# A change to a kernel

A Trainium2 kernel in raw Bass. Each change is traced through the code before it is run; then its result is given, and at the end why.

## The inputs

The reference program's inputs, by name, type and shape:

~~~text
L0_attn_x: float32 [4, 1024, 128]
L0_attn_conv_w: float32 [3, 128]
L0_attn_W_bc: float32 [128, 32]
L0_attn_b_bc: float32 [32]
L0_attn_W_dt: float32 [128, 8]
L0_attn_b_dt: float32 [8]
L0_attn_W_dtp: float32 [8, 128]
L0_attn_b_dtp: float32 [128]
L0_attn_A_log: float32 [128, 16]
L0_attn_Dcoeff: float32 [128]
L0_ffn_w_gate: float32 [352, 128]
L0_ffn_w_up: float32 [352, 128]
L0_ffn_w_down: float32 [128, 352]
~~~

## The kernel

This version passes the check below.

~~~python
import concourse.bass as bass
from concourse import mybir
from contextlib import ExitStack
fp32 = mybir.dt.float32
bf16 = mybir.dt.bfloat16
u16 = mybir.dt.uint16
ALU = mybir.AluOpType
ACT = mybir.ActivationFunctionType
AX = mybir.AxisListType
BATCH, LENGTH, D = 4, 1024, 128
N = 16
RANK = 8
INNER = 352
UNIT = 512
UNITS = BATCH * LENGTH // UNIT
TILES = UNIT // 128
E = 128 // N
GROUPS = D // E
QUAD = 32
QUADS = D // QUAD
PARTS = 3
STACK = PARTS * QUAD
BLOCK = 16
CHUNKS = [(0, 128), (128, 128), (256, 96)]
EPS = 1e-5
GROUP_OF = [(k % QUADS) * (GROUPS // QUADS) + k // QUADS for k in range(GROUPS)]
RESTACKS = PARTS * QUADS
DB = 4
PRODUCTS = 8
ODD_STATES = 4
EXPONENT, MAGIC = 0x7F80, 1.5 * 2.0 ** 22
TIE_DOWN = 1.0 - 2.0 ** -23
DVE_PREP, DVE_GATE, DVE_QUANT, DVE_DOWN = 1, 10, 6, 2
ACT_PREP = 1
POOL_NORM = 1
MULTIPLES = (2, 4, 6, 8, 10, 16, 2 * GROUPS, 2 * (2 + 4), 2 * DVE_GATE, 32 * RESTACKS)
def blocked(t):
    return t.rearrange("p (b k) -> p b k", k=BLOCK)
def spread_out(t):
    return t.rearrange("p (b a) -> p b a", a=1).broadcast_to([t.shape[0], t.shape[1], BLOCK])
FIRST_PAIR = 1
class Unit:
    def __init__(self, first, pair=None, multiples=None):
        self.first, self.pair, self.multiples = first, pair, multiples
    def at(self, each, more=0):
        if self.pair is None:
            return self.first * each + more
        return self.multiples[2 * each] + (self.first * each + more)
    def nth(self, each, more=0):
        if self.pair is None:
            return self.first // 2 * each + more
        return self.multiples[each] + (self.first // 2 * each + more)
    def beyond(self, n):
        return self.first + (0 if self.pair is None else 2 * FIRST_PAIR) >= n
def run(engine, step, multiples):
    def units(i, *loop):
        return [Unit(i + n, *loop) if loop or 0 <= i + n < UNITS else None for n in (1, 0, -1, -2, -3)]
    for i in range(-1, 2 * FIRST_PAIR + 1):
        step(*units(i), i % 2)
    with engine.Fori(FIRST_PAIR, UNITS // 2 - 1) as pair:
        of_pair = {m: engine.snap(pair * m) for m in multiples}
        step(*units(1, pair, of_pair), 1)
        step(*units(2, pair, of_pair), 0)
    for i in range(UNITS - 1, UNITS + 3):
        step(*units(i), i % 2)
def later(s, a, k, ahead, p):
    k += ahead
    unit, k, p = (s, k, p) if k < GROUPS else (a, k - GROUPS, 1 - p)
    return (unit, k, p) if unit is not None else None
class Order:
    def __init__(self, engine, semaphore, per_unit):
        self.engine, self.semaphore, self.per_unit = engine, semaphore, per_unit
        self.counted = None
    def unit(self, u):
        self.u, self.n = u, 0
    def mark(self, instruction):
        self.n += 1
        return instruction.then_inc(self.semaphore, 1)
    def need(self):
        self.engine.wait_ge(self.semaphore, self.u.at(self.per_unit, self.n))
def wait_apart(engine, register, met, semaphore, u, each, more):
    value = u.at(each, more)
    if u.pair is not None:
        engine.reg_mov(register, value)
        value = engine.snap(register)
    engine.wait_ge(met, 1)
    engine.wait_ge(semaphore, value)
def build(nc, x, conv_w, w_bc, b_bc, w_dt, b_dt, w_dtp, b_dtp, a_log, dcoeff, w_gate, w_up, w_down, out):
    x_tiles = x.rearrange("b (h q p) d -> (b h) p q d", p=128, q=TILES)
    out_tiles = out.rearrange("b (h q p) d -> (b h) p q d", p=128, q=TILES)
    x_rows = x.rearrange("b l d -> d (b l)")
    ctx = ExitStack()
    with ctx:
        ctx.enter_context(nc.allow_non_contiguous_dma(reason="small weights by column; one row of x per unit"))
        def sb(name, shape, dt=fp32):
            return ctx.enter_context(nc.sbuf_tensor(name, shape, dt))
        def pb(name, shape):
            return ctx.enter_context(nc.psum_tensor(name, shape, fp32))
        def sem(name):
            return ctx.enter_context(nc.semaphore(name))
        ident = sb("ident", [128, 128])
        spread = sb("spread", [STACK, GROUPS // QUADS, N, E], bf16)
        member = sb("member", [128, N, E])
        member_e = sb("member_e", [128, E])
        gather = sb("gather", [128, GROUPS // QUADS, QUAD])
        wbc = sb("wbc", [128, 2 * N])
        wbc_rep = sb("wbc_rep", [128, 2, N, E])
        bbc_rep = sb("bbc_rep", [128, 2])
        wdt_t = sb("wdt_t", [RANK, D])
        bdt = sb("bdt", [RANK, 1])
        wdtp = sb("wdtp", [RANK, D])
        bdtp = sb("bdtp", [D, 1])
        wz = sb("wz", [D, D])
        bz = sb("bz", [D, 1])
        alog = sb("alog", [128, GROUPS])
        aexp = sb("aexp", [128, GROUPS])
        aneg = sb("aneg", [128, GROUPS])
        taps = sb("taps", [128, 3])
        dskip = sb("dskip", [128, 1])
        dskip1 = sb("dskip1", [128, 1])
        tap_diag = sb("tap_diag", [128, 3, 128])
        skip_diag = sb("skip_diag", [128, 128])
        half = sb("half", [128, TILES])
        WCOLS = 2 * 3 * D + INNER
        gate_t = sb("gate_t", [128, INNER])
        up_t = sb("up_t", [128, INNER])
        down_t = sb("down_t", [128, 3, D])
        x_tok = [sb(f"x_tok{h}", [128, TILES, D]) for h in range(2)]
        x_feat = [sb(f"x_feat{h}", [128, UNIT + 2]) for h in range(2)]
        tanh_c = sb("tanh_c", [128, UNIT])
        u_feat = sb("u_feat", [128, UNIT])
        z_log = sb("z_log", [128, UNIT])
        z_relu = sb("z_relu", [128, UNIT])
        dtx = sb("dtx", [128, 2, UNIT])
        rest = sb("rest", [128, 2, UNIT])
        parts = sb("parts", [128, PARTS, 2, UNIT], bf16)
        stack = [sb(f"stack{h}", [STACK, QUADS, 2, UNIT], bf16) for h in range(2)]
        b_rep = [sb(f"b_rep{h}", [128, UNIT]) for h in range(2)]
        c_rep = [sb(f"c_rep{h}", [128, UNIT]) for h in range(2)]
        db = [sb(f"db{j}", [128, UNIT]) for j in range(DB)]
        states = [sb("states0", [128, GROUPS, UNIT]), sb("states1", [128, ODD_STATES, UNIT])]
        product = sb("product", [128, PRODUCTS, UNIT])
        r_feat = sb("r_feat", [128, UNIT])
        norm_bufs = [(sb(f"stats{n}", [128, TILES, 6]), sb(f"moments{n}", [128, TILES, 2]),
                      sb(f"var_eps{n}", [128, TILES]), sb(f"mean_neg{n}", [128, TILES]),
                      sb(f"rstd{n}", [128, TILES]), sb(f"shift{n}", [128, TILES])) for n in range(2)]
        x1 = [sb(f"x1_{h}", [128, TILES, D]) for h in range(2)]
        xq = sb("xq", [128, TILES, D])
        xq_t = sb("xq_t", [128, UNIT])
        gate_tanh = sb("gate_tanh", [128, 2, INNER])
        hidden = sb("hidden", [128, TILES, INNER])
        up = sb("up", [128, TILES, INNER])
        hq = sb("hq", [128, TILES, INNER])
        hq_t = sb("hq_t", [128, 3, UNIT])
        res2 = sb("res2", [128, TILES, D])
        y_all = sb("y_all", [128, UNITS, TILES * D])
        class Quant:
            def __init__(self, name, width):
                blocks = width // BLOCK
                self.amax, self.scale, self.recip, self.inv = (
                    sb(f"{name}_{what}", [128, blocks]) for what in ("amax", "scale", "recip", "inv"))
                self.norm, self.sum = (sb(f"{name}_{what}", [128, width]) for what in ("norm", "sum"))
                self.magic = sb(f"{name}_magic", [128, width], bf16)
        qx = Quant("qx", TILES * D)
        qh = Quant("qh", TILES * INNER)
        def flat(t):
            return t.rearrange("p q d -> p (q d)")
        wraw, wquant = flat(hidden[:])[:, 0:WCOLS], flat(hq[:])[:, 0:WCOLS]
        ps_decay = [pb(f"ps_decay{j}", [128, UNIT]) for j in range(2)]
        ps_dtx = [pb(f"ps_dtx{j}", [128, UNIT]) for j in range(2)]
        ps_y = pb("ps_y", [128, UNIT])
        ps_prep = pb("ps_prep", [128, UNIT])
        ps_f1 = pb("ps_f1", [128, 512])
        ps_f2 = pb("ps_f2", [128, 512])
        ps_gate = (ps_f1, ps_prep)
        vec_in = sem("vec_in")
        w_in = sem("w_in")
        masks = sem("masks")
        small = sem("small")
        decay_in = sem("decay_in")
        selectors = sem("selectors")
        z_weights = sem("z_weights")
        setup_order = sem("setup_order")
        wq_ready = sem("wq_ready")
        wt_ready = sem("wt_ready")
        wt_taken = sem("wt_taken")
        x_in = [sem(f"x_in{h}") for h in range(2)]
        halo_in = [sem(f"halo_in{h}") for h in range(2)]
        prep_mm = sem("prep_mm")
        prep_evac = sem("prep_evac")
        tanh_done = sem("tanh_done")
        u_done = sem("u_done")
        z_order = sem("z_order")
        z_evac = sem("z_evac")
        log_done = sem("log_done")
        prep_order = sem("prep_order")
        dtx_done = sem("dtx_done")
        part_done = sem("part_done")
        rest_done = sem("rest_done")
        low_part_done = sem("low_part_done")
        stacked = sem("stacked")
        dt_rep = sem("dt_rep")
        dtx_rep = sem("dtx_rep")
        decay_done = sem("decay_done")
        db_done = sem("db_done")
        scan_done = sem("scan_done")
        product_done = sem("product_done")
        sum_done = sem("sum_done")
        res_done = sem("res_done")
        gate_order = sem("gate_order")
        gate_mm = sem("gate_mm")
        var_done = [sem(f"var_done{n}") for n in range(2)]
        norm_order = [sem(f"norm_order{n}") for n in range(2)]
        shift_done = [sem(f"shift_done{n}") for n in range(2)]
        x1_done = sem("x1_done")
        x_code_done = sem("x_code_done")
        xq_done = sem("xq_done")
        xq_evac = sem("xq_evac")
        tanh_g_done = sem("tanh_g_done")
        silu_done = sem("silu_done")
        up_evac = sem("up_evac")
        hidden_done = sem("hidden_done")
        quant_order = sem("quant_order")
        h_inv_done = sem("h_inv_done")
        h_norm_done = sem("h_norm_done")
        h_code_done = sem("h_code_done")
        hq_done = sem("hq_done")
        down_mm = sem("down_mm")
        hq_evac = sem("hq_evac")
        down_order = sem("down_order")
        res2_done = sem("res2_done")
        y_done = sem("y_done")
        stored = sem("stored")
        block = ctx.enter_context(nc.Block())
        @block.sync
        def _(sp):
            def load(a, o):
                unit = sp.snap(a.at(1))
                if a.beyond(2):
                    sp.wait_ge(prep_mm, a.at(5, -2 * 5 + 1))
                sp.dma_start(x_tok[o][:], x_tiles[bass.ds(unit, 1)].rearrange("a p q d -> (a p) q d"))\
                  .then_inc(x_in[o], 16)
            def load_halo(a, o):
                row = sp.snap(a.at(UNIT, -1 if o else UNIT))
                if a.beyond(2):
                    sp.wait_ge(sum_done, a.at(GROUPS // QUADS, 1 - 2 * GROUPS // QUADS))
                halo = x_feat[1][:, 0:1] if o else x_feat[0][:, UNIT + 1:UNIT + 2]
                sp.dma_start(halo, x_rows[:, bass.ds(row, 1)]).then_inc(halo_in[o], 16)
            load(Unit(0), 0)
            for dst, src in (
                (taps[:], conv_w.rearrange("k d -> d k")), (wdt_t[:], w_dt.rearrange("d r -> r d")), (wdtp[:], w_dtp),
                (bdt[:], b_dt.rearrange("(p a) -> p a", a=1)),
                (bdtp[:], b_dtp.rearrange("(p a) -> p a", a=1)),
                (wbc[:], w_bc),
                (dskip[:], dcoeff.rearrange("(p a) -> p a", a=1)),
            ):
                sp.dma_start(dst, src).then_inc(vec_in, 16)
            for j, (start, rows) in enumerate(CHUNKS):
                for i, w in enumerate((w_gate, w_up)):
                    sp.dma_start(wraw[0:rows, (i * 3 + j) * D:(i * 3 + j + 1) * D],
                                 w[start:start + rows, :]).then_inc(w_in, 16)
            sp.dma_start(wraw[:, 6 * D:6 * D + INNER], w_down).then_inc(w_in, 16)
            def restack(a, o):
                for c in range(PARTS):
                    if c < 2:
                        sp.wait_ge(part_done, a.at(2, c + 1))
                    else:
                        sp.wait_ge(low_part_done, a.at(1, 1))
                    for q in range(QUADS):
                        sp.dma_start(stack[o][c * QUAD:(c + 1) * QUAD, q, :, :],
                                     parts[q * QUAD:(q + 1) * QUAD, c, :, :]).then_inc(stacked, 16)
            def step(a, s, f, g, h, p):
                if a is not None:
                    if a.beyond(1):
                        load(a, 1 - p)
                    load_halo(a, 1 - p)
                    restack(a, 1 - p)
                if h is not None:
                    unit = sp.snap(h.at(1))
                    sp.wait_ge(y_done, h.at(1, 1))
                    sp.dma_start(out_tiles[bass.ds(unit, 1)].rearrange("a p q d -> (a p) q d"),
                                 y_all[:, bass.ds(unit, 1), :].rearrange("p a (q d) -> p (a q) d", d=D))\
                      .then_inc(stored, 16)
            run(sp, step, (2, 4, 2 * (GROUPS // QUADS), 10, 16, 2 * UNIT))
            sp.wait_ge(stored, 16 * UNITS)
        @block.scalar
        def _(act):
            a_view = a_log.rearrange("(g e) n -> e n g", e=E)
            b_view = b_bc.rearrange("(k n) -> n k", k=2)
            for e in range(E):
                act.dma_start(alog[e:128:E, :], a_view[e]).then_inc(decay_in, 16)
                act.dma_start(bbc_rep[e:128:E, :], b_view).then_inc(decay_in, 16)
            order = Order(act, z_order, ACT_PREP)
            counted = act.alloc_register("act_counted")
            def decay(s, k):
                act.wait_ge(dt_rep, s.at(GROUPS, k + 1))
                g = GROUP_OF[k]
                nc.scalar.activation(ps_decay[k % 2][:], ps_decay[k % 2][:], ACT.Exp,
                                     scale=aneg[:, g:g + 1]).then_inc(decay_done, 1)
            def setup_decay():
                act.wait_ge(decay_in, 16 * 2 * E)
                act.wait_ge(vec_in, 16 * 7)
                nc.scalar.activation(aexp[:], alog[:], ACT.Exp).then_inc(small, 1)
                act.wait_ge(small, 1)
                nc.scalar.activation(aneg[:], aexp[:], ACT.Copy, scale=-1.0).then_inc(small, 1)
                act.wait_ge(z_weights, 1)
                nc.scalar.activation(wz[:], ps_f1[:, 0:D], ACT.Copy).then_inc(small, 1)
                nc.scalar.activation(bz[:], ps_f1[:, D:D + 1], ACT.Identity, bias=bdtp[:]).then_inc(small, 1)
                act.wait_ge(small, 4)
            def setup_weights(slot):
                if slot == 13:
                    act.wait_ge(wt_ready, 1)
                    nc.scalar.activation(gate_t[:], ps_f1[:, 0:INNER], ACT.Copy).then_inc(wt_taken, 1)
                    act.wait_ge(wt_ready, 2)
                    nc.scalar.activation(up_t[:], ps_f2[:, 0:INNER], ACT.Copy).then_inc(wt_taken, 1)
                if slot == 15:
                    act.wait_ge(wt_ready, 3)
                    for j, (_, rows) in enumerate(CHUNKS):
                        nc.scalar.activation(down_t[0:rows, j, :], ps_f1[0:rows, j * D:(j + 1) * D],
                                             ACT.Copy).then_inc(wt_taken, 1)
            def prep(a, o, slot):
                if slot == 0:
                    act.wait_ge(prep_mm, a.at(5, 1))
                    if a.beyond(2):
                        act.wait_ge(sum_done, a.at(GROUPS // QUADS, 1 - 2 * GROUPS // QUADS))
                    nc.scalar.activation(x_feat[o][:, 1:UNIT + 1], ps_prep[:], ACT.Copy).then_inc(prep_evac, 1)
                if slot == 3:
                    act.wait_ge(prep_mm, a.at(5, 2))
                    if a.beyond(1):
                        act.wait_ge(u_done, a.at(1))
                    nc.scalar.activation(tanh_c[:], ps_prep[:], ACT.Tanh).then_inc(tanh_done, 1)
                if slot == 5:
                    act.wait_ge(prep_mm, a.at(5, 3))
                    if a.beyond(1):
                        act.wait_ge(dtx_done, a.at(1))
                    nc.scalar.activation(z_relu[:], ps_prep[:], ACT.Relu, bias=bz[:])
                    order.unit(a)
                    order.mark(nc.scalar.activation(z_log[:], ps_prep[:], ACT.Abs, bias=bz[:]))
                    order.need()
                    nc.scalar.activation(z_log[:], z_log[:], ACT.Exp, scale=-1.0).then_inc(z_evac, 1)
                if slot == 6:
                    act.wait_ge(z_evac, a.at(1, 1))
                    nc.scalar.activation(z_log[:], z_log[:], ACT.Ln, bias=1.0).then_inc(log_done, 1)
                if slot == 8:
                    act.wait_ge(dtx_done, a.at(1, 1))
                    if a.beyond(1):
                        act.wait_ge(stacked, a.at(16 * RESTACKS))
                    nc.scalar.activation(parts[:, 0], dtx[:], ACT.Copy).then_inc(part_done, 1)
                if slot == 10:
                    act.wait_ge(rest_done, a.at(1, 1))
                    nc.scalar.activation(parts[:, 1], rest[:], ACT.Copy).then_inc(part_done, 1)
                if slot == 8:
                    act.wait_ge(prep_mm, a.at(5, 4))
                    if a.beyond(2):
                        act.wait_ge(db_done, a.at(GROUPS, -GROUPS))
                    nc.scalar.activation(b_rep[o][:], ps_prep[:], ACT.Identity,
                                         bias=bbc_rep[:, 0:1]).then_inc(prep_evac, 1)
                if slot == 10:
                    act.wait_ge(prep_mm, a.at(5, 5))
                    if a.beyond(2):
                        act.wait_ge(product_done, a.at(GROUPS, -GROUPS))
                    nc.scalar.activation(c_rep[o][:], ps_prep[:], ACT.Identity,
                                         bias=bbc_rep[:, 1:2]).then_inc(prep_evac, 1)
            def gate(f, o, slot):
                if slot == 2:
                    act.wait_ge(sum_done, f.at(GROUPS // QUADS, GROUPS // QUADS))
                    nc.scalar.activation(r_feat[:], ps_y[:], ACT.Copy).then_inc(res_done, 1)
                if slot == 6:
                    act.wait_ge(shift_done[0], f.at(1, 1))
                    if f.beyond(2):
                        act.wait_ge(res2_done, f.at(1, -1))
                    for i in range(TILES):
                        last = nc.scalar.activation(x1[o][:, i, :], ps_f1[:, i * D:(i + 1) * D], ACT.Identity,
                                                    scale=norm_bufs[0][4][:, i:i + 1],
                                                    bias=norm_bufs[0][5][:, i:i + 1])
                    last.then_inc(x1_done, 1)
                if slot == 10:
                    act.wait_ge(gate_mm, f.at(2 + TILES, 2))
                    nc.scalar.activation(xq_t[:], ps_f1[:], ACT.Copy).then_inc(xq_evac, 1)
                if 11 <= slot < 15:
                    i = slot - 11
                    act.wait_ge(gate_mm, f.at(2 + TILES, 3 + i))
                    if f.beyond(1) or i >= 2:
                        act.wait_ge(silu_done, f.at(TILES, i - 1))
                    nc.scalar.activation(gate_tanh[:, i % 2, :], ps_gate[i % 2][:, 0:INNER], ACT.Tanh,
                                         scale=0.5).then_inc(tanh_g_done, 1)
                    if i == 0 and f.beyond(1):
                        act.wait_ge(hidden_done, f.at(TILES))
                    nc.scalar.activation(up[:, i, :], ps_f2[:, 0:INNER], ACT.Copy).then_inc(up_evac, 1)
            def down(h, slot):
                if slot in (1, 2):
                    for j in ((0, 1) if slot == 1 else (2,)):
                        rows = CHUNKS[j][1]
                        act.wait_ge(down_mm, h.at(4, 1 + j))
                        nc.scalar.activation(hq_t[0:rows, j, :], (ps_f2 if j == 1 else ps_f1)[0:rows, :],
                                             ACT.Copy).then_inc(hq_evac, 1)
                if slot == 15:
                    wait_apart(act, counted, decay_done, shift_done[1], h, 1, 1)
                    for i in range(TILES):
                        last = nc.scalar.activation(
                            y_all[:, bass.ds(h.at(1), 1), i * D:(i + 1) * D].rearrange("p a d -> p (a d)"),
                            res2[:, i, :], ACT.Identity,
                            scale=norm_bufs[1][4][:, i:i + 1], bias=norm_bufs[1][5][:, i:i + 1])
                    last.then_inc(y_done, 1)
            def step(a, s, f, g, h, p):
                for k in range(GROUPS):
                    if k == 2 and a is not None and not a.beyond(1):
                        setup_decay()
                    at = later(s, a, k, 1, p)
                    if at:
                        decay(*at[:2])
                    if s is not None:
                        if not s.beyond(1):
                            setup_weights(k)
                    if h is not None:
                        down(h, k)
                    if f is not None:
                        gate(f, 1 - p, k)
                    if a is not None:
                        prep(a, 1 - p, k)
            run(act, step, MULTIPLES)
        @block.gpsimd
        def _(pool):
            nc.gpsimd.memset(ident[:], 0.0).then_inc(masks, 1)
            nc.gpsimd.memset(spread[:], 0.0).then_inc(masks, 1)
            nc.gpsimd.memset(member[:], 0.0).then_inc(masks, 1)
            nc.gpsimd.memset(half[:], -0.5).then_inc(masks, 1)
            pool.wait_ge(masks, 4)
            nc.gpsimd.affine_select(out=ident[:], in_=ident[:], compare_op=ALU.not_equal, fill=1.0, base=0,
                                    pattern=[[-1, 128]], channel_multiplier=1).then_inc(masks, 1)
            nc.gpsimd.affine_select(out=member[:], in_=member[:], compare_op=ALU.not_equal, fill=1.0, base=0,
                                    pattern=[[-E, N], [-1, E]], channel_multiplier=1).then_inc(masks, 1)
            for c in range(PARTS):
                pool.wait_ge(masks, 6 + c)
                nc.gpsimd.affine_select(out=spread[:], in_=spread[:], compare_op=ALU.not_equal, fill=1.0,
                                        base=-QUAD * c, pattern=[[-E, GROUPS // QUADS], [0, N], [-1, E]],
                                        channel_multiplier=1).then_inc(masks, 1)
            orders = [Order(pool, norm_order[n], POOL_NORM) for n in range(2)]
            def times_c(s, k, p):
                pool.wait_ge(scan_done, s.at(GROUPS, k + 1))
                if k == 0:
                    pool.wait_ge(prep_evac, s.at(3, 3))
                if k % QUADS == 0 and (s.beyond(1) or k >= PRODUCTS):
                    pool.wait_ge(sum_done, s.at(GROUPS // QUADS, (k - PRODUCTS) // QUADS + 1))
                state = states[p][:, k % states[p].shape[1], :]
                nc.gpsimd.tensor_tensor(product[:, k % PRODUCTS, :], state, c_rep[p][:],
                                        ALU.mult).then_inc(product_done, 1)
            def norm(u, n):
                _, _, var_eps, mean_neg, rstd, shift = norm_bufs[n]
                pool.wait_ge(var_done[n], u.at(1, 1))
                orders[n].unit(u)
                orders[n].mark(nc.gpsimd.tensor_tensor(rstd[:], var_eps[:], half[:], ALU.pow))
                orders[n].need()
                nc.gpsimd.tensor_tensor(shift[:], mean_neg[:], rstd[:], ALU.mult).then_inc(shift_done[n], 1)
            def prep(a, slot):
                if slot == 11:
                    pool.wait_ge(part_done, a.at(2, 2))
                    if a.beyond(1):
                        pool.wait_ge(stacked, a.at(16 * RESTACKS))
                    nc.gpsimd.tensor_tensor(parts[:, 2], rest[:], parts[:, 1], ALU.subtract)\
                      .then_inc(low_part_done, 1)
            def gate(f, slot):
                if slot == 4:
                    norm(f, 0)
                if slot == 9:
                    pool.wait_ge(x_code_done, f.at(1, 1))
                    if f.beyond(1):
                        pool.wait_ge(gate_mm, f.at(2 + TILES, 2 - 2 - TILES))
                    nc.gpsimd.tensor_tensor(blocked(flat(xq[:])), blocked(qx.norm[:]),
                                            spread_out(qx.scale[:]), ALU.mult).then_inc(xq_done, 1)
            def times_up(f, i):
                pool.wait_ge(silu_done, f.at(TILES, i + 1))
                pool.wait_ge(up_evac, f.at(TILES, i + 1))
                nc.gpsimd.tensor_tensor(hidden[:, i, :], hidden[:, i, :], up[:, i, :], ALU.mult).then_inc(hidden_done, 1)
            def quant(g, slot):
                if slot == 6:
                    pool.wait_ge(h_inv_done, g.at(1, 1))
                    nc.gpsimd.tensor_tensor(blocked(qh.norm[:]), blocked(flat(hidden[:])),
                                            spread_out(qh.inv[:]), ALU.mult).then_inc(h_norm_done, 1)
                if slot == 13:
                    pool.wait_ge(h_code_done, g.at(1, 1))
                    if g.beyond(1):
                        pool.wait_ge(down_mm, g.at(4, -1))
                    nc.gpsimd.tensor_tensor(blocked(flat(hq[:])), blocked(qh.norm[:]),
                                            spread_out(qh.scale[:]), ALU.mult).then_inc(hq_done, 1)
            def step(a, s, f, g, h, p):
                for k in range(GROUPS):
                    if s is not None:
                        times_c(s, k, p)
                    if h is not None and k == 5:
                        norm(h, 1)
                    if g is not None:
                        quant(g, k)
                    if k == 0 and g is not None:
                        times_up(g, 3)
                    if f is not None:
                        gate(f, k)
                    if k >= 13 and f is not None:
                        times_up(f, k - 13)
                    if a is not None:
                        prep(a, k)
            run(pool, step, MULTIPLES)
        @block.vector
        def _(dve):
            setup = Order(dve, setup_order, 0)
            order_p = Order(dve, prep_order, DVE_PREP)
            order_g = Order(dve, gate_order, DVE_GATE)
            order_q = Order(dve, quant_order, DVE_QUANT)
            order_d = Order(dve, down_order, DVE_DOWN)
            counted = dve.alloc_register("dve_counted")
            setup.unit(Unit(0))
            setup.mark(nc.vector.memset(wraw[96:128, 2 * D:3 * D], 0.0))
            setup.mark(nc.vector.memset(wraw[96:128, 5 * D:6 * D], 0.0))
            setup.mark(nc.vector.memset(x_feat[0][:, 0:1], 0.0))
            setup.mark(nc.vector.memset(x_feat[1][:, UNIT + 1:UNIT + 2], 0.0))
            setup.mark(nc.vector.memset(gather[:], 0.0))
            dve.wait_ge(masks, 6)
            dve.wait_ge(vec_in, 16 * 7)
            for i in range(3):
                nc.vector.tensor_scalar(tap_diag[:, i], ident[:], taps[:, i:i + 1], 0.5, ALU.mult, ALU.mult)
            for i in range(2):
                nc.vector.tensor_copy(
                    wbc_rep[:, i], wbc[:, i * N:(i + 1) * N].rearrange("p (n a) -> p n a", a=1)
                    .broadcast_to([128, N, E]))
            setup.mark(nc.vector.tensor_scalar(dskip1[:], dskip[:], 1.0, None, ALU.add))
            setup.mark(nc.vector.tensor_reduce(out=member_e[:], in_=member[:].rearrange("p n e -> p e n"),
                                               axis=AX.X, op=ALU.add))
            setup.need()
            for j in range(GROUPS // QUADS):
                nc.vector.tensor_copy(gather[:, j, j * E:(j + 1) * E], member_e[:])
            nc.vector.tensor_scalar(skip_diag[:], ident[:], dskip1[:], None, ALU.mult).then_inc(selectors, 1)
            def quant_op(n, src, dst, b, order, width, twice=1.0):
                blocks = width // BLOCK
                magic, norm = b.magic[:, 0:width], b.norm[:, 0:width]
                if n == 0:
                    return nc.vector.tensor_reduce(out=b.amax[:, 0:blocks], in_=blocked(src), axis=AX.X,
                                                   op=ALU.max, apply_absolute_value=True)
                if n == 1:
                    return nc.vector.tensor_scalar(b.scale[:, 0:blocks], b.amax[:, 0:blocks], 1.0 / (6.0 * twice),
                                                   1e-12, ALU.mult, ALU.max)
                if n == 2:
                    return nc.vector.reciprocal(b.recip[:, 0:blocks], b.scale[:, 0:blocks])
                if n == 3:
                    return nc.vector.tensor_scalar(b.inv[:, 0:blocks], b.recip[:, 0:blocks], TIE_DOWN / twice,
                                                   None, ALU.mult)
                if n == 4:
                    return nc.vector.tensor_tensor(blocked(norm), blocked(src), spread_out(b.inv[:, 0:blocks]),
                                                   ALU.mult)
                if n == 5:
                    high = norm.bitcast(u16).rearrange("p (w two) -> p w two", two=2)[:, :, 1]
                    return nc.vector.tensor_scalar(magic.bitcast(u16), high, EXPONENT, None, ALU.bitwise_and)
                if n == 6:
                    return nc.vector.tensor_scalar(magic, magic, 1.0, MAGIC, ALU.max, ALU.mult)
                if n == 7:
                    return nc.vector.tensor_tensor(b.sum[:, 0:width], norm, magic, ALU.add)
                if n == 8:
                    return nc.vector.tensor_tensor(norm, b.sum[:, 0:width], magic, ALU.subtract)
                return nc.vector.tensor_tensor(blocked(dst), blocked(norm), spread_out(b.scale[:, 0:blocks]),
                                               ALU.mult)
            def setup_weights(slot):
                if 1 <= slot <= 10:
                    if slot == 1:
                        dve.wait_ge(w_in, 16 * 7)
                    n = slot - 1
                    setup.need()
                    last = quant_op(n, wraw, wquant, qh, setup, WCOLS)
                    if n < 9:
                        setup.mark(last)
                    else:
                        last.then_inc(wq_ready, 1)
            def times_b(s, k, p):
                if k == 0:
                    dve.wait_ge(prep_evac, s.at(3, 2))
                dve.wait_ge(dtx_rep, s.at(GROUPS, k + 1))
                if s.beyond(1) or k >= DB:
                    dve.wait_ge(scan_done, s.at(GROUPS, k - DB + 1))
                nc.vector.tensor_tensor(db[k % DB][:], ps_dtx[k % 2][:], b_rep[p][:], ALU.mult).then_inc(db_done, 1)
            def scan(s, k, p):
                if p == 1 and k >= ODD_STATES:
                    dve.wait_ge(product_done, s.at(GROUPS, k - ODD_STATES + 1))
                elif s.beyond(2):
                    dve.wait_ge(product_done, s.at(GROUPS, k - 2 * GROUPS + (GROUPS if p else 0) + 1))
                dve.wait_ge(decay_done, s.at(GROUPS, k + 1))
                dve.wait_ge(db_done, s.at(GROUPS, k + 1))
                nc.vector.tensor_tensor_scan(
                    out=states[p][:, k % states[p].shape[1], :], data0=ps_decay[k % 2][:], data1=db[k % DB][:],
                    initial=states[0][:, k, UNIT - 1:UNIT] if p else 0.0,
                    op0=ALU.mult, op1=ALU.add).then_inc(scan_done, 1)
            def prep(a, o, slot):
                if slot == 3:
                    dve.wait_ge(tanh_done, a.at(1, 1))
                    if a.beyond(1):
                        dve.wait_ge(prep_mm, a.at(5))
                    nc.vector.scalar_tensor_tensor(
                        out=u_feat[:], in0=tanh_c[:], scalar=1.0, in1=ps_prep[:],
                        op0=ALU.add, op1=ALU.mult).then_inc(u_done, 1)
                if slot == 7:
                    order_p.need()
                    assert order_p.n == DVE_PREP
                    nc.vector.tensor_tensor(dtx[:, 1, :], dtx[:, 0, :], x_feat[o][:, 1:UNIT + 1],
                                            ALU.mult).then_inc(dtx_done, 1)
                if slot == 9:
                    dve.wait_ge(part_done, a.at(2, 1))
                    if a.beyond(1):
                        dve.wait_ge(low_part_done, a.at(1))
                    nc.vector.tensor_tensor(rest[:], dtx[:], parts[:, 0], ALU.subtract).then_inc(rest_done, 1)
            def dt(a):
                dve.wait_ge(log_done, a.at(1, 1))
                if a.beyond(1):
                    dve.wait_ge(part_done, a.at(2))
                order_p.unit(a)
                order_p.mark(nc.vector.tensor_tensor(dtx[:, 0, :], z_relu[:], z_log[:], ALU.add))
            def moments_of(n, order, src, first):
                stats, moments, var_eps, mean_neg, _, _ = norm_bufs[n]
                if first:
                    for i in range(TILES):
                        last = nc.vector.bn_stats(stats[:, i, :], src[:, i, :])
                    return order.mark(last)
                wait_apart(dve, counted, selectors, order.semaphore, order.u, order.per_unit, order.n)
                for i in range(TILES):
                    last = nc.vector.bn_aggr(moments[:, i, :], stats[:, i, :])
                order.mark(last)
                order.need()
                nc.vector.tensor_scalar(mean_neg[:], moments[:, :, 0], -1.0, None, ALU.mult)
                return nc.vector.tensor_scalar(var_eps[:], moments[:, :, 1], EPS, None, ALU.add)\
                         .then_inc(var_done[n], 1)
            def gate(f, o, slot, early):
                tok = ps_f1[:, :].rearrange("p (q d) -> p q d", q=TILES)
                src = flat(x1[o][:])
                places = {(6, False): (0,), (7, True): (1,), (7, False): (2, 3), (8, True): (4,),
                          (8, False): (5, 6), (9, True): (7,), (9, False): (8,)}
                if (slot, early) == (4, True):
                    order_g.unit(f)
                    dve.wait_ge(gate_mm, f.at(2 + TILES, 1))
                    moments_of(0, order_g, tok, True)
                if (slot, early) == (4, False):
                    moments_of(0, order_g, tok, False)
                for n in places.get((slot, early), ()):
                    if n == 0:
                        dve.wait_ge(x1_done, f.at(1, 1))
                        if f.beyond(1):
                            dve.wait_ge(xq_done, f.at(1))
                    else:
                        order_g.need()
                    last = quant_op(n, src, None, qx, order_g, TILES * D)
                    if n < 8:
                        order_g.mark(last)
                    else:
                        last.then_inc(x_code_done, 1)
                        assert order_g.n == DVE_GATE, order_g.n
                if slot >= 12 and not early:
                    i = slot - 12
                    if i == 0 and f.beyond(1):
                        dve.wait_ge(h_norm_done, f.at(1))
                    dve.wait_ge(tanh_g_done, f.at(TILES, i + 1))
                    nc.vector.scalar_tensor_tensor(
                        out=hidden[:, i, :], in0=gate_tanh[:, i % 2, :], scalar=1.0, in1=ps_gate[i % 2][:, 0:INNER],
                        op0=ALU.add, op1=ALU.mult).then_inc(silu_done, 1)
            def quant(g, slot, early):
                places = {(2, False): (0,), (3, True): (1,), (3, False): (2,), (4, True): (3,),
                          (10, False): (5,), (11, True): (6,), (11, False): (7,), (12, False): (8,)}
                for n in places.get((slot, early), ()):
                    if n == 0:
                        order_q.unit(g)
                        dve.wait_ge(hidden_done, g.at(TILES, TILES))
                        if g.beyond(1):
                            dve.wait_ge(hq_done, g.at(1))
                    elif n == 5:
                        dve.wait_ge(h_norm_done, g.at(1, 1))
                    else:
                        order_q.need()
                    last = quant_op(n, flat(hidden[:]), None, qh, order_q, TILES * INNER, 2.0)
                    if n == 3:
                        last.then_inc(h_inv_done, 1)
                    elif n == 8:
                        last.then_inc(h_code_done, 1)
                        assert order_q.n == DVE_QUANT, order_q.n
                    else:
                        order_q.mark(last)
            def down(h, o, slot, early):
                if (slot, early) == (4, False):
                    dve.wait_ge(down_mm, h.at(4, 4))
                    nc.vector.tensor_tensor(flat(res2[:]), ps_f2[:], flat(x1[o][:]), ALU.add).then_inc(res2_done, 1)
                if (slot, early) == (5, True):
                    order_d.unit(h)
                    dve.wait_ge(res2_done, h.at(1, 1))
                    moments_of(1, order_d, res2, True)
                if (slot, early) == (5, False):
                    moments_of(1, order_d, res2, False)
                    assert order_d.n == DVE_DOWN, order_d.n
            def step(a, s, f, g, h, p):
                for k in range(GROUPS):
                    at = later(s, a, k, 1, p)
                    if at:
                        times_b(*at)
                    if k == 7 and a is not None:
                        dt(a)
                    for early in (True, False):
                        if not early and s is not None:
                            scan(s, k, p)
                            if not s.beyond(1):
                                setup_weights(k)
                        if h is not None:
                            down(h, 1 - p, k, early)
                        if g is not None:
                            quant(g, k, early)
                        if f is not None:
                            gate(f, 1 - p, k, early)
                    if a is not None:
                        prep(a, 1 - p, k)
            run(dve, step, MULTIPLES)
        @block.tensor
        def _(pe):
            pe.wait_ge(masks, 9)
            pe.wait_ge(selectors, 1)
            nc.tensor.matmul(ps_f1[:, 0:D], wdt_t[:], wdtp[:], start=True, stop=True)
            nc.tensor.matmul(ps_f1[:, D:D + 1], wdtp[:], bdt[:], start=True, stop=True).then_inc(z_weights, 1)
            def setup_weights(slot):
                if slot == 12:
                    pe.wait_ge(wq_ready, 1)
                    for i, bank in enumerate((ps_f1, ps_f2)):
                        for j, (start, rows) in enumerate(CHUNKS):
                            last = nc.tensor.transpose(bank[:, start:start + rows],
                                                       wquant[0:rows, (i * 3 + j) * D:(i * 3 + j + 1) * D],
                                                       ident[0:rows, 0:rows])
                        last.then_inc(wt_ready, 1)
                if slot == 14:
                    pe.wait_ge(wt_taken, 1)
                    for j, (start, rows) in enumerate(CHUNKS):
                        last = nc.tensor.transpose(ps_f1[0:rows, j * D:(j + 1) * D],
                                                   wquant[:, 6 * D + start:6 * D + start + rows], ident[:])
                    last.then_inc(wt_ready, 1)
            def decay_of(s, k, p):
                g = GROUP_OF[k]
                if k == 0:
                    pe.wait_ge(stacked, s.at(16 * RESTACKS, 16 * RESTACKS))
                if s.beyond(1) or k >= 2:
                    pe.wait_ge(scan_done, s.at(GROUPS, k - 1))
                nc.tensor.matmul(ps_decay[k % 2][:], spread[:, g % (GROUPS // QUADS)],
                                 stack[p][:, g // (GROUPS // QUADS), 0, :], start=True, stop=True).then_inc(dt_rep, 1)
            def dtx_of(s, k, p):
                g = GROUP_OF[k]
                if k == 0:
                    pe.wait_ge(stacked, s.at(16 * RESTACKS, 16 * RESTACKS))
                if s.beyond(1) or k >= 2:
                    pe.wait_ge(db_done, s.at(GROUPS, k - 1))
                nc.tensor.matmul(ps_dtx[k % 2][:], spread[:, g % (GROUPS // QUADS)],
                                 stack[p][:, g // (GROUPS // QUADS), 1, :], start=True, stop=True).then_inc(dtx_rep, 1)
            def sum_states(s, m, p):
                if m == 0 and s.beyond(1):
                    pe.wait_ge(res_done, s.at(1))
                pe.wait_ge(product_done, s.at(GROUPS, (m + 1) * QUADS))
                if m == 0:
                    for q in range(QUADS):
                        nc.tensor.matmul(ps_y[q * QUAD:(q + 1) * QUAD, :], skip_diag[:, q * QUAD:(q + 1) * QUAD],
                                         x_feat[p][:, 1:UNIT + 1], start=True, stop=False)
                for q in range(QUADS):
                    last = nc.tensor.matmul(ps_y[q * QUAD:(q + 1) * QUAD, :], gather[:, m],
                                            product[:, (m * QUADS + q) % PRODUCTS, :],
                                            start=False, stop=(m == GROUPS // QUADS - 1))
                last.then_inc(sum_done, 1)
            def prep(a, o, slot):
                if slot == 0:
                    pe.wait_ge(x_in[o], a.nth(16, 16))
                    if a.beyond(1):
                        pe.wait_ge(prep_evac, a.at(3))
                    if a.beyond(3):
                        pe.wait_ge(silu_done, a.at(TILES, -2 * TILES))
                    for i in range(TILES):
                        last = nc.tensor.transpose(ps_prep[:, i * 128:(i + 1) * 128], x_tok[o][:, i, :], ident[:])
                    last.then_inc(prep_mm, 1)
                if slot == 2:
                    pe.wait_ge(prep_evac, a.at(3, 1))
                    pe.wait_ge(halo_in[o], a.nth(16, 16))
                    for i in range(3):
                        last = nc.tensor.matmul(ps_prep[:], tap_diag[:, i], x_feat[o][:, i:i + UNIT],
                                                start=(i == 0), stop=(i == 2))
                    last.then_inc(prep_mm, 1)
                if slot == 4:
                    if not a.beyond(1):
                        pe.wait_ge(small, 4)
                    pe.wait_ge(u_done, a.at(1, 1))
                    nc.tensor.matmul(ps_prep[:], wz[:], u_feat[:], start=True, stop=True).then_inc(prep_mm, 1)
                if slot == 6:
                    pe.wait_ge(z_evac, a.at(1, 1))
                    nc.tensor.matmul(ps_prep[:], wbc_rep[:, 0], u_feat[:], start=True, stop=True).then_inc(prep_mm, 1)
                if slot == 9:
                    pe.wait_ge(prep_evac, a.at(3, 2))
                    nc.tensor.matmul(ps_prep[:], wbc_rep[:, 1], u_feat[:], start=True, stop=True).then_inc(prep_mm, 1)
            def gate(f, a, slot):
                if slot == 3:
                    pe.wait_ge(res_done, f.at(1, 1))
                    if f.beyond(2):
                        pe.wait_ge(hq_evac, f.at(3, -3))
                    elif f.beyond(1):
                        pe.wait_ge(up_evac, f.at(TILES))
                    for i in range(TILES):
                        last = nc.tensor.transpose(ps_f1[:, i * D:(i + 1) * D], r_feat[:, i * 128:(i + 1) * 128],
                                                   ident[:])
                    last.then_inc(gate_mm, 1)
                if slot == 10:
                    pe.wait_ge(x1_done, f.at(1, 1))
                    pe.wait_ge(xq_done, f.at(1, 1))
                    for i in range(TILES):
                        last = nc.tensor.transpose(ps_f1[:, i * 128:(i + 1) * 128], xq[:, i, :], ident[:])
                    last.then_inc(gate_mm, 1)
                if 11 <= slot < 15:
                    i = slot - 11
                    if i == 0:
                        pe.wait_ge(xq_evac, f.at(1, 1))
                        if f.beyond(2):
                            pe.wait_ge(res2_done, f.at(1, -1))
                        elif f.beyond(1):
                            pe.wait_ge(up_evac, f.at(TILES))
                        else:
                            pe.wait_ge(wt_taken, 5)
                    elif i == 1:
                        if a is not None:
                            pe.wait_ge(prep_evac, a.at(3, 3))
                    else:
                        pe.wait_ge(silu_done, f.at(TILES, i - 1))
                    nc.tensor.matmul(ps_gate[i % 2][:, 0:INNER], xq_t[:, i * 128:(i + 1) * 128], gate_t[:],
                                     start=True, stop=True)
                    if i:
                        pe.wait_ge(up_evac, f.at(TILES, i))
                    nc.tensor.matmul(ps_f2[:, 0:INNER], xq_t[:, i * 128:(i + 1) * 128], up_t[:],
                                     start=True, stop=True).then_inc(gate_mm, 1)
            def down(h, g, slot):
                if slot in (1, 2):
                    if slot == 1:
                        pe.wait_ge(hq_done, h.at(1, 1))
                        if g is not None:
                            pe.wait_ge(silu_done, g.at(TILES, TILES))
                            pe.wait_ge(up_evac, g.at(TILES, TILES))
                    else:
                        pe.wait_ge(hq_evac, h.at(3, 1))
                    for j in ((0, 1) if slot == 1 else (2,)):
                        start, rows = CHUNKS[j]
                        bank = ps_f2 if j == 1 else ps_f1
                        for i in range(TILES):
                            last = nc.tensor.transpose(bank[0:rows, i * 128:(i + 1) * 128],
                                                       hq[:, i, start:start + rows], ident[:])
                        last.then_inc(down_mm, 1)
                if slot == 3:
                    pe.wait_ge(hq_evac, h.at(3, 3))
                    for i in range(TILES):
                        for j, (_, rows) in enumerate(CHUNKS):
                            last = nc.tensor.matmul(ps_f2[:, i * D:(i + 1) * D], hq_t[0:rows, j, i * 128:(i + 1) * 128],
                                                    down_t[0:rows, j, :], start=(j == 0), stop=(j == 2))
                    last.then_inc(down_mm, 1)
            def step(a, s, f, g, h, p):
                for k in range(GROUPS):
                    at = later(s, a, k, 1, p)
                    if at:
                        decay_of(*at)
                    at = later(s, a, k, 2, p)
                    if at:
                        dtx_of(*at)
                    if s is not None:
                        if k % QUADS == 1 and k > QUADS:
                            sum_states(s, k // QUADS - 1, p)
                        if not s.beyond(1):
                            setup_weights(k)
                    if k == 2 and f is not None:
                        sum_states(f, GROUPS // QUADS - 1, 1 - p)
                    if k == 2 and h is not None:
                        down(h, g, k)
                    if f is not None:
                        gate(f, a, k)
                    if k != 2 and h is not None:
                        down(h, g, k)
                    if a is not None:
                        prep(a, 1 - p, k)
            run(pe, step, MULTIPLES)
_INS = ['L0_attn_x', 'L0_attn_conv_w', 'L0_attn_W_bc', 'L0_attn_b_bc', 'L0_attn_W_dt', 'L0_attn_b_dt',
        'L0_attn_W_dtp', 'L0_attn_b_dtp', 'L0_attn_A_log', 'L0_attn_Dcoeff', 'L0_ffn_w_gate', 'L0_ffn_w_up',
        'L0_ffn_w_down']
def kernel(**inputs):
    import numpy as _np
    import concourse.bacc as _bacc
    from concourse.bass_utils import run_bass_kernel_spmd as _run
    nc = _bacc.Bacc("TRN2", target_bir_lowering=False, num_devices=1)
    arrays, args = {}, []
    for name in _INS:
        a = _np.ascontiguousarray(inputs[name])
        arrays[f"in_{name}"] = a
        args.append(nc.dram_tensor(f"in_{name}", a.shape, mybir.dt.from_np(a.dtype), kind="ExternalInput").ap())
    args.append(nc.dram_tensor("out_0", (BATCH, LENGTH, D), fp32, kind="ExternalOutput").ap())
    build(nc, *args)
    r = _run(nc, [arrays], core_ids=[0])
    return r.results[0]["out_0"]
~~~

## The check

Each version is built for the chip and then run in the instruction-level simulator with its race detector on. The run must end, and the outputs must be finite and agree with the reference within bounds. A version can fail by a data race, a semaphore race, a deadlock, NaN or inf, wrong values, a read of memory that it has not written, or a refusal by the build. The simulator fills memory that was never written with NaN and refuses most reads of bytes that still belong to an earlier tile.

## Change 1, to the kernel above

~~~diff
--- before.py
+++ after.py
@@ -269,19 +269,23 @@
                     for q in range(QUADS):
                         sp.dma_start(stack[o][c * QUAD:(c + 1) * QUAD, q, :, :],
                                      parts[q * QUAD:(q + 1) * QUAD, c, :, :]).then_inc(stacked, 16)
+            def store(h, more):
+                unit = sp.snap(h.at(1, more))
+                sp.wait_ge(y_done, h.at(1, more + 1))
+                sp.dma_start(out_tiles[bass.ds(unit, 1)].rearrange("a p q d -> (a p) q d"),
+                             y_all[:, bass.ds(unit, 1), :].rearrange("p a (q d) -> p (a q) d", d=D))\
+                  .then_inc(stored, 16)
             def step(a, s, f, g, h, p):
                 if a is not None:
                     if a.beyond(1):
                         load(a, 1 - p)
                     load_halo(a, 1 - p)
+                if h is not None and h.beyond(1):
+                    store(h, -1)
+                if a is not None:
                     restack(a, 1 - p)
-                if h is not None:
-                    unit = sp.snap(h.at(1))
-                    sp.wait_ge(y_done, h.at(1, 1))
-                    sp.dma_start(out_tiles[bass.ds(unit, 1)].rearrange("a p q d -> (a p) q d"),
-                                 y_all[:, bass.ds(unit, 1), :].rearrange("p a (q d) -> p (a q) d", d=D))\
-                      .then_inc(stored, 16)
             run(sp, step, (2, 4, 2 * (GROUPS // QUADS), 10, 16, 2 * UNIT))
+            store(Unit(UNITS - 1), 0)
             sp.wait_ge(stored, 16 * UNITS)
         @block.scalar
         def _(act):
@@ -587,13 +591,6 @@
                     initial=states[0][:, k, UNIT - 1:UNIT] if p else 0.0,
                     op0=ALU.mult, op1=ALU.add).then_inc(scan_done, 1)
             def prep(a, o, slot):
-                if slot == 3:
-                    dve.wait_ge(tanh_done, a.at(1, 1))
-                    if a.beyond(1):
-                        dve.wait_ge(prep_mm, a.at(5))
-                    nc.vector.scalar_tensor_tensor(
-                        out=u_feat[:], in0=tanh_c[:], scalar=1.0, in1=ps_prep[:],
-                        op0=ALU.add, op1=ALU.mult).then_inc(u_done, 1)
                 if slot == 7:
                     order_p.need()
                     assert order_p.n == DVE_PREP
@@ -604,6 +601,13 @@
                     if a.beyond(1):
                         dve.wait_ge(low_part_done, a.at(1))
                     nc.vector.tensor_tensor(rest[:], dtx[:], parts[:, 0], ALU.subtract).then_inc(rest_done, 1)
+            def u_of(a):
+                dve.wait_ge(tanh_done, a.at(1, 1))
+                if a.beyond(1):
+                    dve.wait_ge(prep_mm, a.at(5))
+                nc.vector.scalar_tensor_tensor(
+                    out=u_feat[:], in0=tanh_c[:], scalar=1.0, in1=ps_prep[:],
+                    op0=ALU.add, op1=ALU.mult).then_inc(u_done, 1)
             def dt(a):
                 dve.wait_ge(log_done, a.at(1, 1))
                 if a.beyond(1):
@@ -693,6 +697,8 @@
                     at = later(s, a, k, 1, p)
                     if at:
                         times_b(*at)
+                    if k == 4 and a is not None:
+                        u_of(a)
                     if k == 7 and a is not None:
                         dt(a)
                     for early in (True, False):
~~~

### Trace

1. The diff, hunk by hunk.
 - SP: `store(h, more)` replaces the inline output DMA. It touches `y_all`, `out_tiles`, `y_done` and `stored`, with unit index `h.at(1, more)`.
 - SP `step`: `store(h, -1)` sits between `load_halo` and `restack`, under `h is not None and h.beyond(1)`; the unit stored is the one before `h`.
 - SP tail: `store(Unit(UNITS - 1), 0)` precedes `sp.wait_ge(stored, 16 * UNITS)`.
 - DVE: slot 3 of `prep` is removed, and the same body becomes `u_of(a)`. It touches `tanh_c`, `ps_prep`, `u_feat`, `tanh_done`, `prep_mm` and `u_done`.
 - DVE `step`: `u_of(a)` is called at k == 4, after `times_b` and before `scan(s, 4, p)`.

2. `u_of` ordering. The waits travelled with the instruction: `dve.wait_ge(tanh_done, a.at(1, 1))` and, beyond unit 0, `prep_mm` at `a.at(5)`. The operands are unchanged: SBUF `tanh_c` and one PSUM input `ps_prep`, so the limit of one PSUM tensor input on VectorE holds. The next writer of `ps_prep` is PE slot 4, behind `pe.wait_ge(u_done, a.at(1, 1))`; the next writer of `tanh_c` is ACT slot 3 of the next unit, behind `act.wait_ge(u_done, a.at(1))`. The previous reader of `u_feat` is PE slot 9 of the previous unit, counted as its fifth `prep_mm`, which `a.at(5)` covers. Nothing is left unordered here.

3. Can moving `u_of` close a cycle? `times_b` at DVE k=4 makes db 5 and needs `dtx_rep` 6 of the unit, from PE at k=3 (`later(s, a, k, 2, p)`), issued before PE's slot 4 wait on `u_done`. It also needs `scan_done` for 5-4+1 = 2, scans already issued by this queue. PE at k=4, before waiting on `u_done`, runs `decay_of` 5, needing `scan_done` 4 (scans 0 to 3, before `u_of`), and `dtx_of` 6, needing `db_done` 5 (dbs 0 to 4, the last at DVE k=3). ACT's tanh at slot 3 follows decay 4, needing `dt_rep` 5 from PE k=3. PE slot 3 in `gate` needs `res_done` from ACT slot 2. None of these needs `u_of` of the same unit. For i=-1, `s` is None, `later` yields None until k=14 (`dtx_of`) or k=15 (the others), and `u_of` runs on `a` = 0. No cycle arises from the DVE hunks.

4. New store index and wait. In a Fori step `h.at(1, -1)` uses `multiples[2]`, and 2 is in the tuple SP gives to `run`. `y_done` is waited at `h.at(1, 0)`, that is h finished units, which covers unit h-1. ACT raises it at slot 15 of the step in which that unit was `h`, one step earlier. Is `restack` held back too long? PE needs `stacked` for `a` only at k=14 or 15 of the current step (`dtx_of`, `decay_of` ahead), while the awaited `y_done` belongs to the previous step's ACT slot 15. Before that point ACT and the others need only restacks of earlier steps, so this order closes.

5. How many stores does SP issue? `UNITS` = 4*1024/512 = 8. `run` gives h = i-3.
 - i = -1, 0, 1, 2: i-3 is -4 to -1, so `h` is None and nothing is stored.
 - `engine.Fori(FIRST_PAIR, UNITS // 2 - 1)` is Fori(1, 3), with pair 1 and 2. The closing Python loop begins at i=7, so the Fori has to cover i = 3, 4, 5, 6, which is two trips of two steps and agrees.
 - i = 7 to 10: h = 4, 5, 6, 7.

6. Does the guard `h.beyond(1)` follow the runtime unit inside the Fori? `beyond` returns `self.first + (0 if self.pair is None else 2 * FIRST_PAIR) >= n`, a Python value fixed when the body is built, for the first trip. For `units(1, pair, of_pair)` h is `Unit(-2, pair)`: -2 + 2 = 0 >= 1 is False. The body's first step therefore contains no store on any trip. For `units(2, pair, of_pair)` h is `Unit(-1, pair)`: -1 + 2 = 1 >= 1 is True, so its store is built.

7. By hand:
 - pair 1: first step, h=0, no store. Second step, h=1: store index 2*1 - 1 - 1 = 0, unit 0.
 - pair 2: first step, h=2: no store, although unit 1 was due here. Second step, h=3: index 4 - 2 = 2, unit 2.
 - i=7: h=4, `Unit(4)` passes the guard, unit 3. i=8: unit 4. i=9: unit 5. i=10: unit 6.
 - Tail: unit 7.
 The stored units are 0, 2, 3, 4, 5, 6 and 7; unit 1 is never stored. The former code stored each `h` unconditionally: 2 per trip over two trips, plus 4, equals 8.

8. Effect on the closing wait. A DMA adds 16 to its semaphore in all, as the Trainium skill's page "DMA: Bandwidth & Descriptors" states. Seven stores give `stored` = 112. The tail is `sp.wait_ge(stored, 16 * UNITS)`, which is 128. No other line increments `stored`, so SP waits for ever.

9. Could something else help or fail earlier? The `y_done` waits use `wait_ge`, so the missing unit-1 store stalls no later store: unit 2 waits for 3, unit 3 for 4, up to unit 7 waiting for 8, all supplied by ACT. `y_all` has a separate row per unit, so the delayed stores read rows nothing rewrites. The compute engines have no wait on `stored` and finish. The absent rows of unit 1 in `out` would be wrong, but the run has to end before outputs are compared.

10. Weighing. The DVE move closes by its carried waits and `u_done`. The store delay meets a build-time guard inside a runtime loop whose first step is both unit 0 and unit 2, and drops the store of unit 1 on every schedule. The forecast is a run in which the other engines finish and SP hangs on `stored` at 112 of 128.

Verdict before the run: it deadlocks (chance of passing: 3 in 100).

### Result

The version deadlocked.

~~~text
DeadlockException: Deadlock detected!
simulate(): machine quiescent with 5 timeline(s) still parked — deadlock:
  The program has branches, so an instruction said to be still to come may never run.
  Core 0: SP is stuck at I-4228 (UnconditionalBranch, just after kernel.py:275): stored (Sem162) is 112 and must be >= 128. Everything found on this core that adds to it has run; SP I-260 (DMACopy, kernel.py:275) is the last in program order.
  Core 0: DVE is stuck at I-4238 (EventSemaphore, just after kernel.py:629): barrier_Pool_Activation_PE_DVE_SP_release (Sem97) is 0 and must be >= 1. PL I-4243 (EventSemaphore) would add 4, but comes 1 instruction after I-4242, where PL is stuck.
  Core 0: ACT is stuck at I-4234 (EventSemaphore, just after kernel.py:404): barrier_Pool_Activation_PE_DVE_SP_release (Sem97) is 0 and must be >= 1. PL I-4243 (EventSemaphore) would add 4, but comes 1 instruction after I-4242, where PL is stuck.
  Core 0: PE is stuck at I-4236 (EventSemaphore, just after kernel.py:854): barrier_Pool_Activation_PE_DVE_SP_release (Sem97) is 0 and must be >= 1. PL I-4243 (EventSemaphore) would add 4, but comes 1 instruction after I-4242, where PL is stuck.
  Core 0: PL is stuck at I-4242 (EventSemaphore, just after kernel.py:458): barrier_Pool_Activation_PE_DVE_SP_gather (Sem96) is 3 and must be >= 4. SP I-4239 (Drain, just after kernel.py:275) would add 1, but comes 1 instruction after I-4228, where SP is stuck.
~~~

## Trying a fix

Steps 6 to 8 found it: `stored` (Sem162) stays at 112 of 128, with SP stuck, because `h.beyond(1)` is decided for pair 1 and drops unit 1 at pair 2. A repair must unroll the h=0 step, leaving a guard true on every remaining trip; `FIRST_PAIR` does that.

~~~diff
--- before.py
+++ after.py
@@ -39,5 +39,5 @@
 def spread_out(t):
     return t.rearrange("p (b a) -> p b a", a=1).broadcast_to([t.shape[0], t.shape[1], BLOCK])
-FIRST_PAIR = 1
+FIRST_PAIR = 2
 class Unit:
     def __init__(self, first, pair=None, multiples=None):
~~~

The opening Python loop now covers i = -1 to 4 and stores unit 0 at i=4. `Fori(2, 3)` covers i=5 and 6, where both guards are true, storing units 1 and 2; the closing loop stores 3 to 6 and the tail 7. Eight stores give 128. Parities and the closing start at i=7 still fit. Risks are a one-trip runtime loop, a longer program and a fault hidden so far in the moved `u_of`; each looks small. Chance of passing: 90 in 100.

The patched version passed the check.

The run confirms that the eight stores meet `16 * UNITS`; the patched version was not run on a chip. The patch cures the fault and keeps both moves. It gives up the loop's repetition: `Fori(2, 3)` makes one trip on every engine. "A repair must unroll the h=0 step" is too strong: the guard in SP's `step` could instead test the runtime unit. The pass does not test the `u_of` move alone.

## Why change 1 failed

A Python condition in a runtime loop body selects instructions when the body is built; it cannot select them per trip. The rule comes from the code of `beyond`. Before the change, the output DMA was built for each `h` that was not None, and the guards built into the body had the same answer on both trips. A chip would be harmed too: the DMA for unit 1 is absent from the program and the final count cannot be met (not run on a chip).

The trace in hindsight. The forecast was right. Step 6 decided it, by evaluating the guard for both body steps; steps 7 and 8 hold as well. False words: step 9's compute engines "finish" and step 10's "the other engines finish". They ran out of work but stayed parked at the closing barrier, four of the five stuck timelines. Steps 2 and 3 on `u_of` stand against the code, and the patched version keeps that move.

To carry over. When work in a runtime loop body is put under a Python guard, or delayed by one unit, evaluate the guard once per body step as built, and compare that answer with the one each trip needs. Then count the instructions executed over all trips against the final semaphore wait.
